# A change to a kernel

A Trainium2 kernel in raw Bass. Each change is traced through the code before it is run; then its result is given, and at the end why.

## The inputs

The reference program's inputs, by name, type and shape:

~~~text
x: float32 [32, 128, 128]
itok_B_0_8: int32 [32]
fside_Bx8_0: float32 [32, 8]
condB_sharedgateprob: float32 [32]
L0_cond_W1: float32 [10, 128, 32]
L0_cond_b1: float32 [10, 32]
L0_cond_W2: float32 [10, 32, 128]
L0_cond_b2: float32 [10, 128]
L0_cond_gamma: float32 [10, 128]
L0_cond_beta: float32 [10, 128]
L0_attn_W_in: float32 [4, 512, 128]
L0_attn_conv_w: float32 [4, 256, 4]
L0_attn_conv_b: float32 [4, 256]
L0_attn_W_x: float32 [4, 40, 256]
L0_attn_W_dt: float32 [4, 256, 8]
L0_attn_b_dt: float32 [4, 256]
L0_attn_A_log: float32 [4, 256, 16]
L0_attn_Dp: float32 [4, 256]
L0_attn_W_out: float32 [4, 128, 256]
L0_attn_ln_w: float32 [4, 128]
L0_attn_ln_b: float32 [4, 128]
L0_cond2_Wg: float32 [8, 128, 512]
L0_cond2_Wu: float32 [8, 128, 512]
L0_cond2_Wd: float32 [8, 512, 128]
L0_cond2_Sg: float32 [128, 512]
L0_cond2_Su: float32 [128, 512]
L0_cond2_Sd: float32 [512, 128]
L0_ffn_wg: float32 [128, 8]
L0_ffn_w_gate: float32 [8, 128, 512]
L0_ffn_w_down: float32 [8, 512, 128]
~~~

## The kernel

This version passes the check below. Parts that the changes do not touch are left out, as marked.

~~~python
import concourse.bass as bass
from concourse import mybir
from contextlib import ExitStack
NSEQ, T, D = 32, 128, 128
NL, DI, NS, NTAP = 4, 256, 16, 4
DTR = 8
NX = 2 * NS + DTR
G = 4
NG = NSEQ // G
TOK = G * T
NH = DI // 128
NIT = NL * NG
ADP, NLANG = 32, 10
NE, F, NF = 8, 512, 4
NE1 = NE + 1
# ... lines 16 to 19 left out
CR = 8
NDA, NHB, NGB, NDB = 4, 4, 4, 2
NK = NS // 2
NSTEP = NH * NK
ROUND = NG // 2
NPR = NS // 4
NST = NE1 * NF
# ... lines 27 to 32 stand in the diff
NXW = 3
# ... lines 34 to 52 stand in the diff
f32, bf16, i32, u32 = mybir.dt.float32, mybir.dt.bfloat16, mybir.dt.int32, mybir.dt.uint32
ALU, ACT, AX = mybir.AluOpType, mybir.ActivationFunctionType, mybir.AxisListType
ds = bass.ds
def setup_phase(nc, A, K, M):
    ctx = ExitStack()
    with ctx:
        def sb(name, shape, dt=f32):
            return ctx.enter_context(nc.sbuf_tensor(name, shape, dt))
        def sem(name):
            return ctx.enter_context(nc.semaphore(name))
# ... lines 63 to 74 left out
        rstd = sb("ad_rstd", [128, G])
# ... lines 76 to 80 left out
        psT = ctx.enter_context(nc.psum_tensor("ad_psT", [128, 512], f32))
# ... lines 82 to 84 left out
        cst, tapped, kept, xTd, xTc, hTd, hTc, summed = (sem(n) for n in ("cst", "tapped", "kept", "xTd", "xTc", "hTd", "hTc", "summed"))
# ... lines 86 to 158 left out
                        pool.tensor_scalar(diags[:, l, c, :], K["ident"][:, :], M["par"][:, l, 6 + c:7 + c], None, ALU.mult)
# ... lines 160 to 226 left out
                        ins = dve.scalar_tensor_tensor(out=K["h_res"][:, ds(g * G + q, 1), :].rearrange("p o d -> p (o d)"), in0=nrm[:, q, :], scalar=rstd[:, q:q + 1], in1=gb[p][:, q, 1, :], op0=ALU.mult, op1=ALU.add)
# ... lines 228 to 235 left out
def psw_uses():
    order = [("T", 0)] + [(what, 0) for what in PRE] + [("T", 1), ("x0", 1)]
    for i in range(NIT):
        for k in sorted(PE_AT):
            for what in PE_AT[k]:
                t = i + AHEAD[what]
                if 0 <= t < NIT:
                    order.append((what, t))
# ... lines 244 to 252 stand in the diff
    return s if i < RING0 else (s % NPR if (i - RING0) % 2 == 0 else NPR - 1 - s % NPR)
def spreads():
    held, last, count, plan = {}, {}, {}, []
    for i in range(NIT):
        for k in range(NSTEP):
# ... lines 258 to 266 left out
def wave_phase(nc, A, K, M, out):
    ctx = ExitStack()
    with ctx:
        def sb(name, shape, dt=f32):
            return ctx.enter_context(nc.sbuf_tensor(name, shape, dt))
        def ps(name, shape):
            return ctx.enter_context(nc.psum_tensor(name, shape, f32))
        def sem(name):
            return ctx.enter_context(nc.semaphore("m_" + name))
        wo, par, negA, xnT = (M[n] for n in ("wo", "par", "negA", "xnT"))
        h_res, ident, wbc = K["h_res"], K["ident"], K["wbc"]
# ... lines 278 to 283 left out
        stats = sb("stats", [128, G, 6])
# ... lines 285 to 291 stand in the diff
        soft = sb("soft", [128, NH, TOK])
        dtu = sb("dtu", [128, NH, TOK])
        xd = sb("xd", [64, TOK])
        yg = [sb(f"yg{p}", [128, NH, TOK]) for p in range(2)]
# ... lines 296 to 302 stand in the diff
        Bhi, Chi = (late[:, 2 * NPR * b:2 * NPR * (b + 1), :].rearrange("p (n s) t -> p n s t", s=2) for b in range(2))
        sg = late[:, 0:NSLG, :]
        xw = late[:, NSLG:NSLG + NXW, :]
        xin = late[:, NSLG + NXW, :].rearrange("p (q d) -> p q d", q=G)
        fwg, fwu = fw[:, 0:NXW, :], fw[:, NXW:2 * NXW, :]
        fwd = fw[:, 2 * NXW:3 * NXW, :].rearrange("p e (t d) -> p e t d", t=NF)
# ... lines 309 to 311 left out
        psG, psU = dB[1][:, 0, :], dB[1][:, 1, :]
        psT = [ps(f"psT{c}", [128, TOK]) for c in range(NH)]
        psD = psT[1]
# ... lines 315 to 318 left out
        (wcur_ld, wready, wfree, dbu, da, scan, prod, half, red, stat, moments, rs1, rs2, rstd_ok, centred, skipped, par_ok, kept_ok, exp_ok, ln_ok, dt_ok, dtu_ok, placed, silu_ok,
         ycopied, ygated, gave, moved, cleared, zero, zeroed, x_ld, x1_ok, x_st, gated, gfree, sg_ok, scaled, upped, acted, downed, sum_ok) = (sem(n) for n in names)
        b_ld, c_ld = ([sem(f"{n}_ld{j}") for j in range(NS // 2)] for n in "bc")
        g_ld, ud_ld = ([sem(f"{n}_ld{j}") for j in range(NXW)] for n in ("fg", "fud"))
# ... lines 323 to 338 left out
        def at_least(eng, sm, v):
            if v > 0:
                eng.wait_ge(sm, v)
# ... lines 342 to 351 left out
        with nc.Block() as block:
            @block.sync
            def _(sp):
# ... lines 355 to 379 left out
                def load_x(d):
                    if d == 0:
                        sp.wait_ge(prod, NSTEP * RING0)
                    at_least(sp, x1_ok, d)
                    sp.dma_start(xin, A["x"][G * d:G * (d + 1)].rearrange("b t d -> t b d")).then_inc(x_ld, 16)
# ... lines 385 to 387 left out
                def load_gate(a):
                    e = a % NE1
                    if a < NXW:
                        sp.wait_ge(moved, helped(NSTEP * NIT))
                        sp.wait_ge(zeroed, 16 * 2 * NE)
                    else:
                        sp.wait_ge(gated, use_g(NF * (a - NXW) + NF - 1) + 1)
                    sp.dma_start(fwg[:, a % NXW, :], A["Wg"][e] if e < NE else A["Sg"]).then_inc(g_ld[a % NXW], 16)
                def load_updown(a):
                    e = a % NE1
                    at_least(sp, downed, NF * (a - NXW + 1))
                    sp.dma_start(fwu[:, a % NXW, :], A["Wu"][e] if e < NE else A["Su"]).then_inc(ud_ld[a % NXW], 16)
                    sp.dma_start(fwd[:, a % NXW, :, :], (A["Wd"][e] if e < NE else A["Sd"]).rearrange("(t p) d -> p t d", p=128)).then_inc(ud_ld[a % NXW], 16)
# ... lines 401 to 406 left out
                for i in range(NIT):
                    for k in range(NSTEP):
                        if i + 1 < NIT and k == 9:
# ... lines 410 to 412 left out
                        if k == 10 and i + 2 < NIT:
                            weights(i + 2)
# ... lines 415 to 429 stand in the diff
                    pe.wait_ge(centred, t + 1)
                    at_least(pe, wfree, W["T", t])
                    for q in range(G):
                        ins = pe.transpose(psW[:, q * T:(q + 1) * T], xc[:, q, :], ident[:, :])
# ... lines 434 to 462 left out
                def project(t):
                    pe.wait_ge(ygated, NH * (t + 1))
                    pe.wait_ge(wfree, W["outT", t])
                    for c in range(NH):
                        ins = pe.matmul(psW[:, :], lhsT=wo[:, layer(t) * NH + c, :], rhs=yg[t % 2][:, c, :], start=(c == 0), stop=(c == NH - 1))
                    ins.then_inc(wready, 1)
                def turn_back(t):
                    pe.wait_ge(wfree, W["out", t])
                    pe.matmul(psW[:, :], lhsT=ident[:, :], rhs=flat(group(t)), start=True, stop=False)
                    for q in range(G):
                        ins = pe.matmul(psW[:, q * T:(q + 1) * T], lhsT=yg[t % 2][:, 0, q * T:(q + 1) * T], rhs=ident[:, :], start=False, stop=(q == G - 1))
                    ins.then_inc(wready, 1)
                def transpose_x(d):
                    pe.wait_ge(x1_ok, d + 1)
                    if d == 0:
                        pe.wait_ge(scan, NSTEP * (FIRST - 1))
                    at_least(pe, gfree, use_t(d))
                    for q in range(G):
                        ins = pe.transpose(psG[:, q * T:(q + 1) * T], h_res[:, G * d + q, :], ident[:, :])
                    ins.then_inc(gated, 1)
                def gate(n):
                    e, f = expert(n)
                    if f == 0:
                        pe.wait_ge(g_ld[e % NXW], 16 * (n // (NF * NXW) + 1))
                    pe.wait_ge(gfree, use_g(n))
                    pe.matmul(psG, lhsT=fwg[:, e % NXW, f * 128:(f + 1) * 128], rhs=flat(n // NST), start=True, stop=True).then_inc(gated, 1)
                def up(n):
                    e, f = expert(n)
                    if f == 0:
                        pe.wait_ge(ud_ld[e % NXW], 32 * (n // (NF * NXW) + 1))
                        pe.wait_ge(scaled, n // NF + 1)
                    at_least(pe, acted, n)
                    pe.matmul(psU, lhsT=fwu[:, e % NXW, f * 128:(f + 1) * 128], rhs=xw[:, e % NXW, :], start=True, stop=True).then_inc(upped, 1)
                def down(n):
                    e, f = expert(n)
# ... lines 498 to 504 stand in the diff
                        if not 0 <= t < NIT:
# ... lines 506 to 508 left out
                        if what == "outT":
                            project(t)
# ... lines 511 to 518 left out
                pre(1, "x0")
                for i in range(NIT):
# ... lines 521 to 541 stand in the diff
                    act.wait_ge(rstd_ok, t + 1)
                    if t > 0:
                        act.wait_ge(wready, W["T", t - 1] + 1)
                    for q in range(G):
                        ins = act.activation(xc[:, q, :], h_res[:, group(t) * G + q, :], ACT.Identity, scale=rstd[:, q:q + 1], bias=nmr[:, q:q + 1])
                    ins.then_inc(centred, 1)
                def pre(t, what):
                    c, p, lay = int(what[-1] == "1"), t % 2, layer(t)
                    if what == "params":
# ... lines 551 to 554 left out
                        act.activation(Acur[p][:, :], negA[:, lay, :], ACT.Copy).then_inc(par_ok, 1)
                        act.wait_ge(par_ok, t + 1)
                    if what == "norm":
                        act.wait_ge(wready, W["T", t] + 1)
                        act.activation(xnT[:, :, NTAP - 1:NTAP - 1 + T], psW[:, :].rearrange("p (q t) -> p q t", q=G), ACT.Identity,
                                       scale=parc[:, 0:1], bias=parc[:, 1:2]).then_inc(wfree, 1)
# ... lines 561 to 628 left out
                def place_gate(n):
                    act.wait_ge(gated, use_g(n) + 1)
                    if n == 0:
                        act.wait_ge(prod, NSTEP * RING0)
                    at_least(act, downed, n + 1 - NSLG)
                    act.activation(sg[:, n % NSLG, :], psG, ACT.Copy).then_inc(gfree, 1)
                def silu_gates(v):
                    act.wait_ge(gfree, use_g(NB * v + NB - 1) + 1)
                    lo = NB * v % NSLG
                    for a, b in ((lo, min(lo + NB, NSLG)), (0, lo + NB - NSLG)):
                        if b > a:
                            ins = act.activation(sg[:, a:b, :], sg[:, a:b, :], ACT.Silu)
                    ins.then_inc(sg_ok, 1)
                def place_sum(d):
                    act.wait_ge(downed, NST * (d + 1))
                    act.activation(flat(d), psD[:, :], ACT.Copy).then_inc(sum_ok, 1)
# ... lines 645 to 649 left out
                for i in range(NIT):
                    for k in range(NSTEP):
                        if k > 0 and assisted(i, k - 1):
# ... lines 653 to 665 stand in the diff
                                place_delta(i - 1)
                            if what == "added" and i > 0:
                                added(i - 1)
                            if what == "sums1" and i > 0:
# ... lines 670 to 672 left out
                            if what == "dtu1" and i < RING0:
# ... lines 674 to 676 left out
                            if what == "turn0" and i >= RING0:
                                place_dtu(i, 0)
# ... lines 679 to 688 stand in the diff
                    ins = dve.memset(dA[b][:, :, :, 0:1], 0.0)
                ins.then_inc(cleared, 1)
                dve.wait_ge(cleared, 1)
                def input_term(i, k):
                    n, c, s = NSTEP * i + k, k // NK, pair(i, k)
# ... lines 694 to 700 left out
                    dve.tensor_tensor(dB[b][:, :, :], (psT[c] if i < RING0 else psT[0])[:, :].unsqueeze(1).broadcast_to([128, 2, TOK]), tile(Blo, Bhi, slot(i, s)), ALU.mult).then_inc(dbu, 1)
# ... lines 702 to 725 left out
                def act_product(n):
                    dve.wait_ge(sg_ok, n // NB + 1)
                    dve.wait_ge(upped, n + 1)
                    dve.tensor_tensor(sg[:, n % NSLG, :], sg[:, n % NSLG, :], psU, ALU.mult).then_inc(acted, 1)
                for t in range(2):
                    statistics(t)
                for i in range(NIT):
                    for k in range(NSTEP):
                        if k == 6 and i + 2 < NIT:
                            statistics(i + 2)
                        input_term(i, k)
# ... lines 737 to 742 stand in the diff
                pool.wait_ge(zero, 1)
                pool.memset(zrow.rearrange("p (n d) -> p n d", d=RW)[:, :, D:D + 1], FAR).then_inc(zero, 1)
                def deviation(t):
# ... lines 746 to 750 left out
                    pool.tensor_tensor(rstd[:, :], vare[:, :], K["nhalf"][:, :], ALU.pow).then_inc(rs2, 1)
                    pool.wait_ge(rs2, t + 1)
                    pool.tensor_tensor(nmr[:, :], negm[:, :], rstd[:, :], ALU.mult).then_inc(rstd_ok, 1)
# ... lines 754 to 770 left out
                def weigh_states(i, k):
# ... lines 772 to 776 left out
                    if i >= FIRST and k in PAIRED:
                        ins.then_inc(half, 1)
                        pool.wait_ge(half, len(PAIRED) * (i - FIRST) + PAIRED.index(k) + 1)
                        ins = pool.tensor_tensor(gg[k % NGB][:, 0, :], gg[k % NGB][:, 0, :], gg[k % NGB][:, 1, :], ALU.add)
                    ins.then_inc(prod, 1)
                def add_x(d):
                    pool.wait_ge(x_ld, 16 * (d + 1))
                    pool.wait_ge(wfree, W["out", NL * ROUND - ROUND + d] + 1)
                    pool.tensor_tensor(residents(d), residents(d), xin, ALU.add).then_inc(x1_ok, 1)
                def scale(a):
                    d, e = a // NE1, a % NE1
                    pool.wait_ge(gfree, use_t(d) + 1)
                    at_least(pool, upped, NF * (a - NXW + 1))
                    pool.tensor_tensor(xw[:, e % NXW, :].rearrange("p (q t) -> p q t", q=G), residents(d), wbc[:, e, G * d:G * (d + 1)].unsqueeze(2).broadcast_to([128, G, T]), ALU.mult).then_inc(scaled, 1)
# ... lines 791 to 794 left out
                for i in range(NIT):
                    for k in range(NSTEP):
                        weigh_states(i, k)
# ... lines 798 to 804 stand in the diff
                        for what in POOL_AT.get(k, ()):
                            if what == "gate1" and i > 0:
                                gate(i - 1, 1)
                            if what == "gate0":
                                gate(i, 0)
                            if what == "rstd" and i + 2 < NIT:
                                deviation(i + 2)
                            if what == "dt" and i + 1 < NIT:
                                time_step(i + 1)
# ... lines 814 to 819 stand in the diff
        def sb(name, shape, dt=f32):
            return ctx.enter_context(nc.sbuf_tensor(name, shape, dt))
        def sem(name):
# ... lines 823 to 829 stand in the diff
        xin = [sb(f"xin{p}", [128, G, D]) for p in range(2)]
        x1g = [sb(f"x1g{p}", [128, G, D]) for p in range(2)]
        x1T = [sb(f"x1T{p}", [128, G, T]) for p in range(2)]
        xw = [sb(f"xw{b}", [128, G, T]) for b in range(NXW)]
        sg = [sb(f"sg{b}", [128, TOK]) for b in range(NSG)]
        ac = [sb(f"ac{b}", [128, TOK]) for b in range(NAC)]
# ... lines 836 to 845 left out
        bank = [ctx.enter_context(nc.psum_tensor(f"d_bank{b}", [128, 512], f32)) for b in range(8)]
        psG, psU, psD, psT, psM = bank[0:2], bank[2:4], bank[4], bank[5], bank[6:8]
        psL, psR, psN = psM[0][:, 0:G * NE], psM[0][:, 64:64 + 2 * G * NE], psT[:, 0:NE]
        names = "x_ld0 x_ld1 x1 trans xT scaled gated upped silued acted summed sum_ok logits tokens log_ok tok_ok".split()
        Q = {n: sem(n) for n in names}
        w_ld = [sem(f"w_ld{e}") for e in range(NE1)]
        wgu_ld = [sem(f"wgu_ld{e}") for e in range(NE1)]
        x1_ok, trans, xT_ok, scaled, gated, upped, silued, acted, summed, sum_ok, logits, tokens, log_ok, tok_ok = (
            Q[n] for n in ("x1 trans xT scaled gated upped silued acted summed sum_ok logits tokens log_ok tok_ok").split())
        x_ld = [Q["x_ld0"], Q["x_ld1"]]
        x_st, scat = K["x_st"], K["scat"]
        chain, made, built, diff_ok, exp_ok, masked, ranked, slots_ok, counted = (
            sem(n) for n in "chain made built diff_ok exp_ok masked ranked slots_ok counted".split())
        NCHAIN = 25
# ... lines 860 to 884 stand in the diff
                for p in range(2):
                    sp.dma_start(K["ewg"][p][:, :], A["w_gate"][p]).then_inc(K["ew_ld"][p], 16)
# ... lines 887 to 893 stand in the diff
                    n += 1
                    ins.then_inc(made, 1)
# ... lines 896 to 905 stand in the diff
                    pool.wait_ge(tok_ok, CR + g + 1)
                    pool.wait_ge(slots_ok, CR + g + 1)
                    for q in range(G):
# ... lines 909 to 915 stand in the diff
                for e in range(NE):
                    pool.memset(rank[:, e:e + 1], float(NE - e))
# ... lines 918 to 921 left out
                for p in range(2):
                    pool.memset(tok[p][:, :, D:RW], 0.0)
# ... lines 924 to 926 left out
                pool.tensor_copy(tid[:, :], tid_i[:, :])
# ... lines 928 to 934 stand in the diff
                        if e == 6:
                            scatter(2 * h)
# ... lines 937 to 948 stand in the diff
                def down(h, r):
# ... lines 950 to 959 stand in the diff
                        pe.wait_ge(sum_ok, CR + g - NDF + 1)
                    at_least(pe, log_ok, CR + g)
                    at_least(pe, slots_ok, CR + g)
                    for q in range(G):
                        ins = pe.matmul(psL[:, q * NE:(q + 1) * NE], lhsT=h_res[:, G * g + q, :], rhs=K["wr"][:, :], start=True, stop=True)
                    ins.then_inc(logits, 1)
# ... lines 966 to 968 left out
                    ins.then_inc(tokens, 1)
                def ranks(g):
                    pe.wait_ge(built, 1)
                    pe.wait_ge(masked, CR + g + 1)
                    pe.matmul(psR, lhsT=tri[:, :], rhs=m12[:, :, :, :].rearrange("p q c e -> p (q c e)"), start=True, stop=False)
# ... lines 974 to 993 stand in the diff
                        for g in posts(h, r, 0):
                            post(g)
                        for g in posts(h, r, 9):
# ... lines 997 to 1003 stand in the diff
                ranks(NG - 1)
# ... lines 1005 to 1014 stand in the diff
                    p = g % 2
                    act.wait_ge(tokens, CR + g + 1)
                    at_least(act, scat[p], 64 * (g - p))
                    act.activation(tok[p][:, :, 0:D], psM[1][:, :].rearrange("p (q d) -> p q d", q=G), ACT.Copy).then_inc(tok_ok, 1)
# ... lines 1019 to 1027 stand in the diff
                        for g in posts(h, r, 8):
                            ratio(g)
                        act.wait_ge(gated, CR + n + 1)
                        at_least(act, acted, CR + n + 1 - NSG)
                        act.activation(sg[r % NSG][:, :], psG[r % 2][:, :], ACT.Silu).then_inc(silued, 1)
                        if h + 1 < NDT and r == 14:
                            copy_x(h + 1)
                    act.wait_ge(summed, CR + NST * (h + 1))
                    act.activation(sums(NDF + h).rearrange("p q d -> p (q d)"), psD[:, :], ACT.Copy).then_inc(sum_ok, 1)
                tokens_out(NG - 1)
# ... lines 1038 to 1045 stand in the diff
                def over_e(v):
                    return v[:, :].unsqueeze(2).broadcast_to([128, G, NE])
                def over_q(v):
# ... lines 1049 to 1057 stand in the diff
                    dve.tensor_copy(lg[:, :, :].rearrange("p q e -> p (q e)"), psL).then_inc(log_ok, 1)
                def choose(g, n, c, vals, best):
                    link(dve.tensor_reduce(best[:, :], vals[:, :, :], AX.X, ALU.max), g, n + 1)
                    link(dve.tensor_tensor(eq[:, :, :], vals[:, :, :], over_e(best), ALU.is_equal), g, n + 2)
                    link(dve.tensor_tensor(score[:, :, :], eq[:, :, :], rank[:, :].unsqueeze(1).broadcast_to([128, G, NE]), ALU.mult), g, n + 3)
                    link(dve.tensor_reduce(keep[:, :], score[:, :, :], AX.X, ALU.max), g, n + 4)
                    link(dve.tensor_tensor(m12[:, :, c, :], score[:, :, :], over_e(keep), ALU.is_equal), g, n + 5)
                def first_choice(g):
                    dve.wait_ge(built, 1)
                    dve.wait_ge(log_ok, CR + g + 1)
# ... lines 1068 to 1070 left out
                def second_choice(g):
                    choose(g, 6, 1, l2, mx2)
                    dve.tensor_tensor(diff[:, :], mx2[:, :], mx1[:, :], ALU.subtract).then_inc(diff_ok, 1)
                def count(g):
# ... lines 1075 to 1077 left out
                    dve.tensor_tensor(cnt[:, G, :, :], cnt[:, G - 1, :, :], m12[:, G - 1, :, :], ALU.add).then_inc(masked, 1)
                def weigh(g):
                    p = g % 2
                    dve.wait_ge(exp_ok, CR + g + 1)
# ... lines 1082 to 1087 left out
                def slots(g):
                    p = g % 2
                    pr = psR.rearrange("p (q c e) -> p q c e", q=G, c=2)
                    dve.wait_ge(ranked, CR + g + 1)
                    dve.tensor_scalar(far[:, :, :, :], pr, float(CAP), FAR, ALU.is_ge, ALU.mult)
                    link(dve.tensor_tensor(place[:, :, :, :], pr, over_q(sgn), ALU.mult), g, 21)
                    link(dve.tensor_tensor(place[:, :, :, :], place[:, :, :, :], over_q(base), ALU.add), g, 22)
                    link(dve.tensor_tensor(place[:, :, :, :], place[:, :, :, :], far[:, :, :, :], ALU.add), g, 23)
# ... lines 1096 to 1104 stand in the diff
                        for g in posts(h, r, 2):
                            logits_out(g)
                        for g in posts(h, r, 3):
                            first_choice(g)
# ... lines 1109 to 1116 left out
                        dve.wait_ge(silued, CR + n + 1)
                        dve.wait_ge(upped, CR + n + 1)
                        at_least(dve, summed, CR + n + 1 - NAC)
                        dve.tensor_tensor(ac[r % NAC][:, :], sg[r % NSG][:, :], psU[r % 2][:, :], ALU.mult).then_inc(acted, 1)
# ... lines 1121 to 1128 left out
                dve.tensor_tensor(K["first"][:, :, :], row[:, :].unsqueeze(1).broadcast_to([128, NE, NCH]), psN.unsqueeze(2).broadcast_to([128, NE, NCH]), ALU.is_lt)
def sparse_phase(nc, A, K, out):
    ctx = ExitStack()
    with ctx:
        def sb(name, shape, dt=f32):
            return ctx.enter_context(nc.sbuf_tensor(name, shape, dt))
        def sem(name):
            return ctx.enter_context(nc.semaphore("e_" + name))
        NHT = CAP // 512
        HC = NCH // NHT
# ... lines 1139 to 1144 left out
        bank = [ctx.enter_context(nc.psum_tensor(f"e_bank{b}", [128, 512], f32)) for b in range(8)]
        psT, psH, psE = bank[0:2], bank[2:6], bank[6:8]
        x_ld = [sem("x_ld0"), sem("x_ld1")]
        picked, homed, weighted, trans, copied, upped, gelud, downed, evac, added = (
            sem(n) for n in "picked homed weighted trans copied upped gelud downed evac added".split())
        tokens = out.rearrange("b t d -> (b t) d")
        def at_least(eng, sm, v):
            if not (isinstance(v, int) and v <= CR):
                eng.wait_ge(sm, v)
# ... lines 1154 to 1157 left out
        with nc.Block() as block:
            @block.sync
            def _(sp):
                for p in range(2):
                    sp.wait_ge(K["scat"][p], 16 * 2 * NSEQ // 2)
                for e in range(NE):
# ... lines 1164 to 1168 left out
                    for c in range(2):
                        sp.dma_start(dx[c][p][:, :, :], A["disp"][c, e].rearrange("(n p) d -> p n d", p=128)).then_inc(x_ld[p], 16)
# ... lines 1171 to 1177 stand in the diff
                    if e > 0:
# ... lines 1179 to 1184 left out
                pool.wait_ge(added, 16 * NCH * NE)
            @block.tensor
            def _(pe):
                for sm in (trans, upped, downed):
                    pe.sem_inc(sm, CR)
                def up(e, p, j, c):
                    h = NHT * e + c
                    if c == 0:
                        pe.wait_ge(w_ld[p], 32 * (j + 1))
                    pe.wait_ge(picked, CR + h + 1)
                    at_least(pe, copied, CR + h - 1)
                    for q in range(4):
                        ins = pe.transpose(psT[c][:, q * 128:(q + 1) * 128], dx[1][p][:, 4 * c + q, 0:D], K["ident"][:, :])
                    ins.then_inc(trans, 1)
                    pe.wait_ge(copied, CR + h + 1)
                    for f in range(NF):
                        at_least(pe, gelud, CR + NF * (h - 1) + f + 1)
                        pe.matmul(psH[f][:, :], lhsT=wg[p][:, f * 128:(f + 1) * 128], rhs=dT[c][:, :], start=True, stop=True).then_inc(upped, 1)
                def down(e, p, c):
                    h = NHT * e + c
                    pe.wait_ge(gelud, CR + NF * (h + 1))
                    at_least(pe, evac, CR + h - 1)
                    for q in range(4):
                        for f in range(NF):
                            ins = pe.matmul(psE[c][:, q * 128:(q + 1) * 128], lhsT=ht[c][:, f, q * 128:(q + 1) * 128], rhs=wd[p][:, f, :], start=(f == 0), stop=(f == NF - 1))
                    ins.then_inc(downed, 1)
# ... lines 1211 to 1228 left out
            def _(dve):
# ... lines 1230 to 1232 left out
                def pick(e, c):
                    p, at = e % 2, slice(HC * c, HC * (c + 1))
# ... lines 1235 to 1245 left out
                for e in range(NE):
# ... lines 1247 to 1258 left out
                    for c in range(NHT):
                        h = NHT * e + c
                        at = slice(HC * c, HC * (c + 1))
                        dve.wait_ge(downed, CR + h + 1)
                        dve.tensor_tensor(eos[p][:, at, :], psE[c][:, :].rearrange("p (q d) -> p q d", q=HC),
                                          dx[1][p][:, at, D + 2].unsqueeze(2).broadcast_to([128, HC, D]), ALU.mult).then_inc(evac, 1)
def mega(nc, A, out):
    ctx = ExitStack()
    with ctx:
        def sb(c, name, shape, dt=f32):
            return c.enter_context(nc.sbuf_tensor(name, shape, dt))
        K = {
            "h_res": sb(ctx, "h_res", [128, NSEQ, D]),
            "ident": sb(ctx, "ident", [128, 128]),
            "eps": sb(ctx, "eps", [128, G]),
            "nhalf": sb(ctx, "nhalf", [128, G]),
            "x_st": [ctx.enter_context(nc.semaphore(f"x_st{p}")) for p in range(2)],
            "scat": [ctx.enter_context(nc.semaphore(f"scat{p}")) for p in range(2)],
            "ew_ld": [ctx.enter_context(nc.semaphore(f"ew_ld{p}")) for p in range(2)],
# ... lines 1278 to 1283 stand in the diff
                "wo": sb(c2, "wo", [128, NL * NH, D]),
# ... lines 1285 to 1294 left out
            K["first"] = sb(c5, "first", [128, NE, NCH], i32)
# ... lines 1296 to 1333 left out
~~~

## The check

Each version is built for the chip and then run in the instruction-level simulator with its race detector on. The run must end, and the outputs must be finite and agree with the reference within bounds. A version can fail by a data race, a semaphore race, a deadlock, NaN or inf, wrong values, a read of memory that it has not written, or a refusal by the build. The simulator fills memory that was never written with NaN and refuses most reads of bytes that still belong to an earlier tile.

## Change 1, to the kernel above

~~~diff
--- before.py
+++ after.py
@@ -27,6 +27,7 @@
 NB = NE1
 NDF = NG // 2
 NDT = NG - NDF
+NSTR = NDF * NST + NB
 FIRST = NL * ROUND - 1
 RING0 = FIRST - 2
 NSLG = NB + 3
@@ -34,19 +35,19 @@
 PRE = ("x0", "x1", "z0", "z1", "bcdt", "dt0", "dt1")
 AHEAD = {"x0": 2, "x1": 1, "z0": 1, "z1": 1, "bcdt": 1, "dt0": 1, "dt1": 1, "outT": -1, "out": -1, "T": 2}
 PE_AT = {0: ["x1"], 1: ["z0"], 2: ["z1"], 4: ["bcdt"], 6: ["dt0"], 7: ["dt1"], 8: ["outT"], 9: ["out"], 12: ["T"], 14: ["x0"]}
-SUM_FIRST = (1, 2, 3, 4, 5, 6, 7, 9, 10, 11, 12, 13, 14, 15)
-ACT_AT = {1: ["params", "dtu1", "norm"], 2: ["turn0"], 4: ["sums1", "x0"], 5: ["x1"], 6: ["z0"], 7: ["z1", "silu"], 10: ["bcdt", "turn1"], 11: ["dt0"],
+SUM_FIRST = (7, 15)
+ACT_AT = {1: ["params", "dtu1", "norm"], 2: ["turn0"], 4: ["sums1", "x0"], 5: ["x1"], 6: ["z0"], 7: ["z1", "silu"], 8: ["bcdt"], 10: ["turn1"], 11: ["dt0"],
           12: ["sums0", "dt1", "softplus"], 13: ["outT"], 14: ["added"], 15: ["centre", "dtu0"]}
 GIVEN = {4: 0, 9: 5, 13: 8}
-POOL_AT = {3: ["gate1"], 6: ["rstd"], 10: ["dt"], 11: ["dtu"], 12: ["gate0"]}
-G_AT = [-8, -7, -6, -5, -4, -3, -2, 0, 1]
-C_AT = [-3, -2, -1, 0, 1, 2, 3, 5, 6]
-U_AT = [5, 7, 9, 10, 12, 13, 15, 17, 19]
-V_AT = [7, 9, 10, 12, 13, 15, 17, 19, 21]
-D_AT = [9, 9, 10, 12, 13, 15, 17, 19, 21]
-T_AT = 4
+POOL_AT = {1: ["gate1"], 6: ["rstd"], 10: ["dt"], 11: ["dtu"], 12: ["gate0"]}
+G_AT = [-11, -9, -7, -6, -5, -4, -2, 0, 1]
+C_AT = [-5, -3, -2, -1, 0, 1, 3, 5, 7]
+U_AT = [5, 7, 9, 11, 13, 15, 17, 19, 20]
+V_AT = [7, 9, 11, 13, 15, 17, 19, 20, 21]
+D_AT = [9, 10, 12, 14, 16, 18, 20, 21, 22]
+T_AT, X_AT = 3, 9
 P_SUM = 11
-PAIRED = [0, 1, 2, 5, 7, 8, 9, 13, 14, 15]
+PAIRED = [0, 2, 3, 5, 7, 8, 9, 13, 14, 15]
 LNEXP = "natural_log_exp_and_others"
 FAR = 65536.0
 RW = D + 4
@@ -244,9 +245,9 @@
     order += [("outT", NIT - 1), ("out", NIT - 1)]
     return {use: n for n, use in enumerate(order)}
 def stream(at, i, k):
-    return [NB * v + m for v in range(NDF * NF) for m in range(NB) if NSTEP * (FIRST + v) + at[m] == NSTEP * i + k]
+    return [NB * v + m for v in range(NDF * NF + 1) for m in range(NB) if NSTEP * (FIRST + v) + at[m] == NSTEP * i + k]
 def openings(at, i, k, lead):
-    return [n // NF for n in range(NDF * NST) if n % NF == 0 and NSTEP * (FIRST + n // NB) + at[n % NB] - lead == NSTEP * i + k]
+    return [n // NF for n in range(NSTR) if n % NF == 0 and NSTEP * (FIRST + n // NB) + at[n % NB] - lead == NSTEP * i + k]
 def pair(i, k):
     return k if k < NK else (k - NK if i < RING0 else NSTEP - 1 - k)
 def slot(i, s):
@@ -285,7 +286,7 @@
         mv = sb("mv", [128, G, 2])
         vare, rstd, negm, nmr = (sb(n, [128, G]) for n in ("vare", "rstd", "negm", "nmr"))
         spare = sb("spare", [128, 1])
-        xc = sb("xc", [128, G, D])
+        xc = K["part"][:, :].rearrange("p (q d) -> p q d", q=G)
         u = [sb(f"u{p}", [128, NH, TOK]) for p in range(2)]
         sz = [sb(f"sz{p}", [128, NH, TOK]) for p in range(2)]
         dt = [sb(f"dt{p}", [128, NH, G, T]) for p in range(2)]
@@ -296,7 +297,7 @@
         Blo = sb("Blo", [128, NPR, 2, TOK])
         Clo = sb("Clo", [128, NPR, 2, TOK])
         late = sb("late", [128, 4 * NPR, TOK])
-        fw = sb("fw", [128, 3 * NXW, F])
+        fw = K["fw"]
         dA = [sb(f"dA{b}", [128, 2, G, T]) for b in range(NDA)]
         hh = [sb(f"hh{b}", [128, 2, TOK]) for b in range(NHB)]
         gg = [sb(f"gg{b}", [128, 2, TOK]) for b in range(NGB)]
@@ -415,15 +416,20 @@
                         if k in (1, 5) and 1 <= i <= NE:
                             clear(2 * (i - 1) + k // 5)
                         d = (i - (FIRST - 1)) // NF
-                        if i % NF == (FIRST - 2) % NF and 0 <= d + 1 < NDF and k == 0:
+                        if i % NF == (FIRST - 2) % NF and 0 <= d + 1 <= NDF and k == 0:
                             load_x(d + 1)
-                        if i % NF == (FIRST - 1) % NF and 0 <= d < NDF and k == 4:
+                        if i % NF == (FIRST - 1) % NF and 0 <= d <= NDF and k == 4:
                             store_x(d)
                         for a in openings(G_AT, i, k, 10):
                             load_gate(a)
                         for a in openings(U_AT, i, k, 10):
                             load_updown(a)
-                sp.wait_ge(zeroed, 16 * 2 * NE)
+                a = NSTR // NF + 1
+                load_gate(a)
+                load_updown(a)
+                for b in (a - 1, a):
+                    sp.wait_ge(g_ld[b % NXW], 16 * (b // NXW + 1))
+                    sp.wait_ge(ud_ld[b % NXW], 32 * (b // NXW + 1))
             @block.tensor
             def _(pe):
                 def transposes(t):
@@ -498,7 +504,7 @@
                     pe.wait_ge(acted, n + 1)
                     if n % NST == 0:
                         at_least(pe, sum_ok, n // NST)
-                    pe.matmul(psD[:, :], lhsT=fwd[:, e % NXW, f, :], rhs=sg[:, n % NSLG, :], start=(n % NST == 0), stop=(n % NST == NST - 1)).then_inc(downed, 1)
+                    pe.matmul(psD[:, :], lhsT=fwd[:, e % NXW, f, :], rhs=sg[:, n % NSLG, :], start=(n % NST == 0), stop=(n % NST == NST - 1 or n == NSTR - 1)).then_inc(downed, 1)
                 def work(i, k):
                     for what in PE_AT.get(k, ()):
                         t = i + AHEAD[what]
@@ -521,21 +527,28 @@
                     for k in range(NSTEP):
                         if k in SUM_FIRST:
                             sum_states(i, k)
-                        for n in stream(D_AT, i, k):
-                            down(n)
                         for n in stream(U_AT, i, k):
                             up(n)
-                        if k == T_AT and i >= FIRST - 1 and (i - FIRST + 1) % NF == 0 and (i - FIRST + 1) // NF < NDF:
+                        if k == T_AT and i >= FIRST - 1 and (i - FIRST + 1) % NF == 0:
                             transpose_x((i - FIRST + 1) // NF)
                         for n in stream(G_AT, i, k):
                             gate(n)
                         work(i, k)
+                        for n in stream(D_AT, i, k):
+                            down(n)
                         if k % NK == 0:
                             skip(i, k // NK)
                         if k not in SUM_FIRST:
                             sum_states(i, k)
-                project(NIT - 1)
-                turn_back(NIT - 1)
+                for k in range(NSTEP):
+                    for n in stream(U_AT, NIT, k):
+                        up(n)
+                    for n in stream(D_AT, NIT, k):
+                        down(n)
+                    if k == 2:
+                        project(NIT - 1)
+                    if k == 4:
+                        turn_back(NIT - 1)
             @block.scalar
             def _(act):
                 def centre(t):
@@ -653,13 +666,16 @@
                             move_given(i, k - 1)
                         for n in stream(C_AT, i, k):
                             place_gate(n)
-                        if k == T_AT + 5 and i >= FIRST - 1 and (i - FIRST + 1) % NF == 0 and (i - FIRST + 1) // NF < NDF:
+                        if k == X_AT and i >= FIRST - 1 and (i - FIRST + 1) % NF == 0:
                             place_x((i - FIRST + 1) // NF)
                         if k == P_SUM and i > FIRST and (i - FIRST) % NF == 0:
                             place_sum((i - FIRST) // NF - 1)
                         for what in ACT_AT.get(k, ()):
                             if i + 1 < NIT:
                                 pre(i + 1, what)
+                            if what == "silu" and i + 1 == NIT:
+                                silu_gates(i - FIRST)
+                                act.preload_act_table_set(LNEXP)
                             if what == "centre" and i + 2 < NIT:
                                 centre(i + 2)
                             if what == "outT" and i > 0:
@@ -679,10 +695,11 @@
                             if what == "turn1" and i >= RING0:
                                 place_dtu(i, 1)
                         decay(i, k)
-                place_sum(NDF - 1)
                 copy_sums(NIT - 1, 1)
                 place_delta(NIT - 1)
                 added(NIT - 1)
+                act.wait_ge(downed, NSTR)
+                act.activation(K["part"][:, :], psD[:, :], ACT.Copy).then_inc(sum_ok, 1)
             @block.vector
             def _(dve):
                 for b in range(NDA):
@@ -737,6 +754,9 @@
                         scan_step(i, k)
                         for n in stream(V_AT, i, k):
                             act_product(n)
+                for k in range(NSTEP):
+                    for n in stream(V_AT, NIT, k):
+                        act_product(n)
             @block.gpsimd
             def _(pool):
                 pool.memset(zrow, 0.0).then_inc(zero, 1)
@@ -798,7 +818,7 @@
                         for a in GIVEN:
                             if GIVEN[a] == k and assisted(i, a):
                                 give(i, a)
-                        if k == 1 and i >= FIRST - 1 and (i - FIRST + 1) % NF == 0 and (i - FIRST + 1) // NF < NDF:
+                        if k == 1 and i >= FIRST - 1 and (i - FIRST + 1) % NF == 0:
                             add_x((i - FIRST + 1) // NF)
                         for a in openings(U_AT, i, k, 2):
                             scale(a)
@@ -814,6 +834,9 @@
                             if what == "dtu" and i + 1 < NIT:
                                 time_input(i + 1)
                 gate(NIT - 1, 1)
+                for k in range(NSTEP):
+                    for a in openings(U_AT, NIT, k, 2):
+                        scale(a)
 def dense_phase(nc, A, K, out):
     ctx = ExitStack()
     with ctx:
@@ -823,7 +846,7 @@
             return ctx.enter_context(nc.semaphore("d_" + name))
         NSG, NAC = 3, 3
         DLAG = 2
-        P_AT = (DLAG + 1, DLAG + 17)
+        P_AT = [(10, 23)] + [(DLAG + 1, DLAG + 17)] * (NDT - 1)
         wbc, h_res, ident = K["wbc"], K["h_res"], K["ident"]
         wgu = sb("wgu", [128, NE1, 2, F])
         wdn = sb("wdn", [128, NE1, NF, D])
@@ -860,25 +883,40 @@
         def at_least(eng, sm, v):
             if not (isinstance(v, int) and v <= CR):
                 eng.wait_ge(sm, v)
+        fw = K["fw"]
+        fwd = fw[:, 2 * NXW:3 * NXW, :].rearrange("p e (t d) -> p e t d", t=NF)
+        kept = {(0, e): (NDF * NE1 + e) % NXW for e in (NB // NF, NB // NF + 1)}
+        def first(h):
+            return NB if h == 0 else 0
+        def gate_w(h, e, f):
+            at = slice(f * 128, (f + 1) * 128)
+            return fw[:, kept[h, e], at] if (h, e) in kept else wgu[:, e, 0, at]
+        def up_w(h, e, f):
+            at = slice(f * 128, (f + 1) * 128)
+            return fw[:, NXW + kept[h, e], at] if (h, e) in kept else wgu[:, e, 1, at]
+        def down_w(h, e, f):
+            return fwd[:, kept[h, e], f, :] if (h, e) in kept else wdn[:, e, f, :]
+        def x_of(h):
+            return h_res[:, G * NDF:G * (NDF + 1), :] if h == 0 else x1T[h % 2][:, :, :]
         def posts(h, r, at):
-            return [2 * h + j for j in range(2) if 2 * h + j < NG - 1 and r == P_AT[j] + at]
+            return [2 * h + j for j in range(2) if 2 * h + j < NG - 1 and r == P_AT[h][j] + at]
         def sums(g):
             return h_res[:, G * g:G * (g + 1), :]
         with nc.Block() as block:
             @block.sync
             def _(sp):
                 def load_x(h):
-                    at_least(sp, x1_ok, CR + h - 1)
+                    at_least(sp, x1_ok, CR + h - 2)
                     sp.dma_start(xin[h % 2][:, :, :], A["x"][(NDF + h) * G:(NDF + h + 1) * G].rearrange("b t d -> t b d")).then_inc(x_ld[h % 2], 16)
-                load_x(0)
-                for e in range(NE1):
+                for e in [a % NE1 for a in range(NB // NF + 2, NB // NF + 2 + NE1)]:
                     sp.dma_start(wgu[:, e, 0, :], A["Wg"][e] if e < NE else A["Sg"]).then_inc(wgu_ld[e], 16)
                     sp.dma_start(wgu[:, e, 1, :], A["Wu"][e] if e < NE else A["Su"]).then_inc(wgu_ld[e], 16)
                     sp.dma_start(wdn[:, e, :, :], (A["Wd"][e] if e < NE else A["Sd"]).rearrange("(t p) d -> p t d", p=128)).then_inc(w_ld[e], 16)
-                    if e == 1:
+                    if e == NB // NF + 3:
                         load_x(1)
-                for h in range(NDT):
-                    sp.wait_ge(x1_ok, CR + h + 1)
+                load_x(2)
+                for h in range(1, NDT):
+                    sp.wait_ge(x1_ok, CR + h)
                     sp.dma_start(out[(NDF + h) * G:(NDF + h + 1) * G].rearrange("b t d -> t b d"), x1g[h % 2][:, :, :]).then_inc(x_st[h % 2], 16)
                     if h + 2 < NDT:
                         load_x(h + 2)
@@ -887,7 +925,7 @@
                     sp.dma_start(K["ewd"][p][:, :, :], A["w_down"][p].rearrange("(t p) d -> p t d", p=128)).then_inc(K["ew_ld"][p], 16)
             @block.gpsimd
             def _(pool):
-                pool.sem_inc(scaled, CR)
+                pool.sem_inc(scaled, CR + NB // NF)
                 n = 0
                 def link(ins):
                     nonlocal n
@@ -896,10 +934,10 @@
                     pool.wait_ge(made, n)
                 def scale(h, e):
                     m = NE1 * h + e
-                    if e == 0:
-                        pool.wait_ge(xT_ok, CR + h + 1)
-                    at_least(pool, upped, CR + NF * (m - NXW) + NF)
-                    pool.tensor_tensor(xw[m % NXW][:, :, :], x1T[h % 2][:, :, :],
+                    if e == 0 and h > 0:
+                        pool.wait_ge(xT_ok, CR + h)
+                    at_least(pool, upped, CR + max(NF * (m - NXW) + NF, NB if m - NXW >= NB // NF else 0))
+                    pool.tensor_tensor(xw[m % NXW][:, :, :], x_of(h),
                                        wbc[:, e, G * (NDF + h):G * (NDF + h + 1)].unsqueeze(2).broadcast_to([128, G, T]), ALU.mult).then_inc(scaled, 1)
                 def scatter(g):
                     p = g % 2
@@ -909,7 +947,7 @@
                         for c in range(2):
                             pool.indirect_dma_start(A["disp"].rearrange("c e s d -> (c e s) d"), bass.IndirectOffsetOnAxis(ap=idx[p][:, q, c:c + 1], axis=0),
                                                     tok[p][:, q, :], None, bounds_check=2 * NSLOT - 1, oob_is_err=False).then_inc(scat[p], 16)
-                for e in range(NXW):
+                for e in range(NB // NF, NB // NF + NXW):
                     scale(0, e)
                 link(pool.memset(ones[:, :], 1.0))
                 link(pool.affine_select(out=tri[:, :], in_=ones[:, :], compare_op=ALU.is_gt, fill=0.0, base=0, pattern=[[1, 128]], channel_multiplier=-1))
@@ -928,7 +966,7 @@
                 pool.tensor_copy(row[:, :], row_i[:, :]).then_inc(built, 1)
                 for h in range(NDT):
                     for e in range(NE1):
-                        if h > 0 or e >= NXW:
+                        if h > 0 or e >= NB // NF + NXW:
                             scale(h, e)
                         if e == 1 and h > 0:
                             scatter(2 * h - 1)
@@ -937,12 +975,14 @@
                 scatter(NG - 1)
             @block.tensor
             def _(pe):
-                for sm in (trans, gated, upped, summed, logits, tokens, ranked):
+                for sm in (trans, logits, tokens, ranked):
                     pe.sem_inc(sm, CR)
+                for sm in (gated, upped, summed):
+                    pe.sem_inc(sm, CR + NB)
                 def transpose_x(h):
                     p = h % 2
-                    pe.wait_ge(x1_ok, CR + h + 1)
-                    at_least(pe, xT_ok, CR + h)
+                    pe.wait_ge(x1_ok, CR + h)
+                    at_least(pe, xT_ok, CR + h - 1)
                     for q in range(G):
                         ins = pe.transpose(psT[:, q * T:(q + 1) * T], x1g[p][:, q, :], ident[:, :])
                     ins.then_inc(trans, 1)
@@ -950,10 +990,12 @@
                     n = NST * h + r
                     if r == 0:
                         at_least(pe, sum_ok, CR + h)
-                    if h == 0 and r % NF == 0:
+                    if h == 0 and r == first(0):
+                        pe.matmul(psD[:, :], lhsT=ident[:, :], rhs=K["part"][:, :], start=True, stop=False)
+                    if h < 2 and r % NF == 0 and (h, r // NF) not in kept:
                         pe.wait_ge(w_ld[r // NF], 16)
                     pe.wait_ge(acted, CR + n + 1)
-                    ins = pe.matmul(psD[:, :], lhsT=wdn[:, r // NF, r % NF, :], rhs=ac[r % NAC][:, :], start=(r == 0), stop=(r == NST - 1))
+                    ins = pe.matmul(psD[:, :], lhsT=down_w(h, r // NF, r % NF), rhs=ac[r % NAC][:, :], start=(r == 0), stop=(r == NST - 1))
                     ins.then_inc(summed, 1)
                 def post(g):
                     if g >= NDF:
@@ -974,20 +1016,20 @@
                     pe.matmul(psR, lhsT=ones[:, :], rhs=cnt[:, 0:G, :, :].rearrange("p q c e -> p (q c e)"), start=False, stop=True).then_inc(ranked, 1)
                 def body(h):
                     p = h % 2
-                    for r in range(NST):
+                    for r in range(first(h), NST):
                         n = NST * h + r
                         e, f = r // NF, r % NF
-                        if r == 0:
-                            pe.wait_ge(xT_ok, CR + h + 1)
-                        if h == 0 and f == 0:
+                        if h > 0 and r == 0:
+                            pe.wait_ge(xT_ok, CR + h)
+                        if h < 2 and f == 0 and (h, e) not in kept:
                             pe.wait_ge(wgu_ld[e], 32)
                         at_least(pe, silued, CR + n - 1)
-                        pe.matmul(psG[r % 2][:, :], lhsT=wgu[:, e, 0, f * 128:(f + 1) * 128], rhs=x1T[p][:, :, :], start=True, stop=True).then_inc(gated, 1)
-                        if f == 0:
+                        pe.matmul(psG[r % 2][:, :], lhsT=gate_w(h, e, f), rhs=x_of(h), start=True, stop=True).then_inc(gated, 1)
+                        if f == 0 or r == first(h):
                             pe.wait_ge(scaled, CR + NE1 * h + e + 1)
                         at_least(pe, acted, CR + n - 1)
-                        pe.matmul(psU[r % 2][:, :], lhsT=wgu[:, e, 1, f * 128:(f + 1) * 128], rhs=xw[(NE1 * h + e) % NXW][:, :, :], start=True, stop=True).then_inc(upped, 1)
-                        if r >= DLAG:
+                        pe.matmul(psU[r % 2][:, :], lhsT=up_w(h, e, f), rhs=xw[(NE1 * h + e) % NXW][:, :, :], start=True, stop=True).then_inc(upped, 1)
+                        if r >= first(h) + DLAG:
                             down(h, r - DLAG)
                         if h + 1 < NDT and r == 12:
                             transpose_x(h + 1)
@@ -997,7 +1039,6 @@
                             ranks(g)
                     for r in range(NST - DLAG, NST):
                         down(h, r)
-                transpose_x(0)
                 for h in range(NDT):
                     body(h)
                 post(NG - 1)
@@ -1005,10 +1046,11 @@
                 pe.matmul(psN, lhsT=ones[:, :], rhs=cnt[:, G, 0, :], start=True, stop=True).then_inc(counted, 1)
             @block.scalar
             def _(act):
-                for sm in (xT_ok, silued, sum_ok, tok_ok, exp_ok):
+                for sm in (xT_ok, sum_ok, tok_ok, exp_ok):
                     act.sem_inc(sm, CR)
+                act.sem_inc(silued, CR + NB)
                 def copy_x(h):
-                    act.wait_ge(trans, CR + h + 1)
+                    act.wait_ge(trans, CR + h)
                     at_least(act, upped, CR + NST * (h - 1))
                     act.activation(x1T[h % 2][:, :, :].rearrange("p q t -> p (q t)"), psT[:, :], ACT.Copy).then_inc(xT_ok, 1)
                 def tokens_out(g):
@@ -1019,9 +1061,8 @@
                 def ratio(g):
                     act.wait_ge(diff_ok, CR + g + 1)
                     act.activation(e2[:, :], diff[:, :], ACT.Exp).then_inc(exp_ok, 1)
-                copy_x(0)
                 for h in range(NDT):
-                    for r in range(NST):
+                    for r in range(first(h), NST):
                         n = NST * h + r
                         for g in posts(h, r, 3):
                             tokens_out(g)
@@ -1038,8 +1079,9 @@
                 ratio(NG - 1)
             @block.vector
             def _(dve):
-                for sm in (x1_ok, acted, log_ok, chain, diff_ok, masked, slots_ok):
+                for sm in (x1_ok, log_ok, chain, diff_ok, masked, slots_ok):
                     dve.sem_inc(sm, CR)
+                dve.sem_inc(acted, CR + NB)
                 def link(ins, g, n):
                     ins.then_inc(chain, 1)
                     dve.wait_ge(chain, CR + NCHAIN * g + n)
@@ -1049,9 +1091,10 @@
                     return v[:, :, :].unsqueeze(1).broadcast_to([128, G, 2, NE])
                 def residual(h):
                     p = h % 2
-                    at_least(dve, trans, CR + h - 1)
-                    at_least(dve, x_st[p], 8 * (h - p))
-                    dve.wait_ge(x_ld[p], 8 * (h - p + 2))
+                    at_least(dve, trans, CR + h - 2)
+                    if h > 2:
+                        dve.wait_ge(x_st[p], 16 * ((h - 1) // 2))
+                    dve.wait_ge(x_ld[p], 16 * ((h + 1) // 2))
                     dve.tensor_tensor(x1g[p][:, :, :], xin[p][:, :, :], h_res[:, G * (NDF + h):G * (NDF + h + 1), :], ALU.add).then_inc(x1_ok, 1)
                 def logits_out(g):
                     dve.wait_ge(logits, CR + g + 1)
@@ -1096,9 +1139,8 @@
                     link(dve.tensor_tensor(place[:, :, :, :], place[:, :, :, :], m12[:, :, :, :], ALU.mult), g, 24)
                     link(dve.tensor_reduce(dest[:, :, :], place[:, :, :, :], AX.X, ALU.add), g, 25)
                     dve.tensor_copy(idx[p][:, :, :], dest[:, :, :]).then_inc(slots_ok, 1)
-                residual(0)
                 for h in range(NDT):
-                    for r in range(NST):
+                    for r in range(first(h), NST):
                         n = NST * h + r
                         if h + 1 < NDT and r == 4:
                             residual(h + 1)
@@ -1171,7 +1213,7 @@
             @block.gpsimd
             def _(pool):
                 for p in range(2):
-                    pool.wait_ge(K["x_st"][p], 16 * NDT // 2)
+                    pool.wait_ge(K["x_st"][p], 16 * (p + 1))
                 for e in range(NE):
                     p = e % 2
                     pool.wait_ge(homed, e + 1)
@@ -1278,6 +1320,8 @@
             "wbc": sb(ctx, "wbc", [128, NE1, NSEQ]),
             "sgp": sb(ctx, "sgp", [128, NSEQ]),
             "wr": sb(ctx, "wr", [128, NE]),
+            "part": sb(ctx, "part", [128, TOK]),
+            "fw": sb(ctx, "fw", [128, 3 * NXW, F]),
         }
         with ExitStack() as c2:
             M = {
~~~

### Trace

1. Hunks in order.
   - Constants: NSTR = 4·36+9 = 153; the SUM_FIRST, ACT, POOL, G, C, U, V and D schedules; X_AT; PAIRED.
   - `stream` gains v = 16; `openings` runs to NSTR.
   - `xc` becomes a view of K["part"]; `fw` becomes K["fw"].
   - Wave sync: load_x and store_x to d = 4, a final load a = 39, closing waits on g_ld and ud_ld.
   - Wave tensor: `stop` at n = 152, `down` moved after `work`, tail loop for i = NIT.
   - Wave scalar: place_x to d = 4, silu at the last i, psD copied to `part`.
   - Wave vector and gpsimd: tail loops, add_x(4), scale.
   - Dense: P_AT per h, `first`, `kept`, `gate_w`/`up_w`/`down_w`, `x_of`; h = 0 starts at r = 9; shifted counts on x1_ok, xT_ok, trans, gated, upped, summed, silued, acted, scaled; the h = 0 prologue calls transpose_x(0), copy_x(0), residual(0) removed.
   - Sparse: x_st wait.
   - mega: new `part` and `fw`.

2. Stream counts. v runs 0..16, so n reaches 9·16+8 = 152, which is NSTR−1. The base step of v = 16 is i = 31; V_AT up to 21 and D_AT up to 22 spill into i = 32, and the tail loops on tensor and vector issue them. G_AT and C_AT end at 1 and 7, so they need no tail. For `scale`, U_AT−2 reaches 18 and Pool has a tail. n = 152 is a = 38, expert 2, f = 0. The work handed over is therefore experts 0, 1 and one quarter of expert 2, which matches `first(0)` = NB = 9.

3. Kept weights. NB // NF = 2, so `kept` is {(0,2): 38%3 = 2, (0,3): 39%3 = 0}. The final `load_gate(39)` writes slot 0 with expert 3 after gate 147 by `use_g(NF * (a - NXW) + NF - 1) + 1`. `load_updown(39)` waits downed 4·37 = 148, the last use of a = 36. Closing waits: slot 2 has loads 2, 5, ..., 38, thirteen, and 16·13 is asked; slot 0 has fourteen, and 16·14 is asked. These agree.

4. add_x(4) at i = 30, k = 1: `pool.wait_ge(wfree, W["out", NL * ROUND - ROUND + d] + 1)` gives W["out",16], while the natural last layer of group 4 is t = 28. Can Pool overtake `added(28)`? That write is issued by scalar at i = 29, k = 14. The next psW use is T(31), and tensor does `at_least(pe, wfree, W["T", t])`, which needs the release of out(28). Scalar's norm at i = 30, k = 1 waits wready of T(31) before `decay(30, 1)`. If Pool's step (30,1) waits for the matching scan, the order is transitive. That wait is in lines 772 to 776, left out, so this remains probable rather than proved.

5. psD in the wave. place_sum(3) falls at i = 31, k = 11, since (31−15)%4 = 0 and 16//4−1 = 3. down(144) waits sum_ok 4 at i = 31, k = 10; the scalar instruction it needs waits for downs only up to n = 143, issued at i = 31, k = 6. No cycle. The last copy into `part` waits downed 153. The older `xc` contents were last read by T(31), whose wready the norm already awaited.

6. Dense counters. gated, upped, summed, silued and acted start at 8+9 = 17. At n = 9 the consumers wait CR+n+1 = 18, the first real increment. At n = 11, `at_least(pe, silued, CR + n - 1)` asks 18, freeing bank psG[1] used by r = 9. scaled starts at 10; scale(0,2) makes 11 = CR+2+1. For m = 5 the upped wait is CR+12, past expert 2, and slots 5%3 and 2%3 agree.

7. The sum is seeded by `lhsT=ident[:, :], rhs=K["part"][:, :], start=True`, then the down at r = 9 has `start=(r == 0)` false, so it accumulates. The Trainium skill's PSUM page says a matmul without the first flag adds where the bits are set, and the seed sets them. This closes.

8. Removed prologue: who makes x1, the transpose and x1T for h = 1?
   - Tensor: `if h + 1 < NDT and r == 12:` gives transpose_x(1) during h = 0; r = 12 lies in range(9, 36), so it is issued.
   - Scalar: `r == 14` gives copy_x(1); 14 lies in the range.
   - Vector: `for r in range(first(h), NST):` followed by `if h + 1 < NDT and r == 4:` and `residual(h + 1)`. For h = 0 the range is 9..35, and r = 4 is not in it.

   Is residual(1) called anywhere else? `residual(0)` before the loop is deleted with nothing put there. The only printed call left is the one guarded by r == 4. Lines 1109 to 1116 are unchanged and left out; the earlier version already issued residual(1) at h = 0, r = 4, so a second call there would have doubled it. residual is thus issued only at h = 1 (for 2) and h = 2 (for 3).

9. Following the count. Vector starts x1_ok with `dve.sem_inc(sm, CR)`, value 8. Tensor, at h = 0, r = 12, after issuing gate, up and down(0, 10), enters transpose_x(1), whose first line is `pe.wait_ge(x1_ok, CR + h)`, so 9. The next possible increment is residual(2) at vector's h = 1, r = 4. To reach it vector must finish h = 0, including r = 13, where it does `dve.wait_ge(upped, CR + n + 1)`, asking 22. Tensor has given upped 17 plus four (r = 9..12), 21, and it issues r = 13 only after the blocked transpose.

   Tensor waits on x1_ok from vector, and vector waits on upped from tensor. The cycle does not depend on timing. Scalar stalls too: copy_x(1) waits trans 9, and r = 13 needs gated 22. Sync's first store waits x1_ok 9.

10. Remaining places. x_st: stores for h = 1, 2, 3 give p1 32 and p0 16, matching `16 * (p + 1)`. x_ld for residual(1) would ask 16·1 on p = 1, consistent with load_x(1). P_AT for h = 0 puts g = 1 at r = 23; the printed offsets reach 9, so r = 32, inside 35; offsets in the left-out vector lines cannot be judged. SBUF growth in the dense phase is 2 KiB + 18 KiB per partition; the total cannot be formed.

11. Weighing. The certain fault is the lost residual(1): the h = 0 loop begins at 9 but its trigger stays at r = 4. It stops the dense phase at tensor's r = 12 on every schedule. The wave-phase concern in step 4 is only possible and has a transitive order. The forecast is a hang in the dense phase, before any output check.

Verdict before the run: it deadlocks (chance of passing: 3 in 100).

### Result

The version deadlocked.

~~~text
DeadlockException: Deadlock detected!
simulate(): machine quiescent with 41 timeline(s) still parked — deadlock:
  core 0 I-18104: parked on SemWait { wait: SyncWait { sync_type: semaphore, id: 196, ant_name: Some("d_x1"), wait_mode: sem_ge_imm, wait_value: Some(9), wait_reg: None }, receive_overhead_ns: 0 }
  core 0 I-18164: parked on SemWait { wait: SyncWait { sync_type: semaphore, id: 201, ant_name: Some("d_upped"), wait_mode: sem_ge_imm, wait_value: Some(24), wait_reg: None }, receive_overhead_ns: 35 }
  core 0 I-18475: parked on SemWait { wait: SyncWait { sync_type: semaphore, id: 196, ant_name: Some("d_x1"), wait_mode: sem_ge_imm, wait_value: Some(9), wait_reg: None }, receive_overhead_ns: 29 }
[cut]
~~~

## Trying a fix

Steps 8 and 9 found this. Both `d_x1` waits for 9, I-18104 and I-18475, need the missing `residual(1)`; `d_upped` 24 fits Pool's `scale(0, 6)`, stalled behind tensor. The message is cut. Vector must issue `residual(1)` before its own `silued` wait at r = 13, so that tensor's r = 12 can go on; the printed triggers 12 and 14 are reachable.

~~~diff
--- before.py
+++ after.py
@@ -1143,5 +1143,5 @@
                     for r in range(first(h), NST):
                         n = NST * h + r
-                        if h + 1 < NDT and r == 4:
+                        if h + 1 < NDT and r == max(4, first(h)):
                             residual(h + 1)
                         for g in posts(h, r, 2):
~~~

At h = 0 the trigger becomes r = 9, so `residual(1)` waits only for `x_ld[1]` at 16, which sync's unconditional `load_x(1)` supplies, and raises `x1_ok` to 9 before `transpose_x(1)` needs it. Later passes keep r = 4, and each residual runs once. No space is added. The remaining risk is a second fault past this point, such as left-out vector post offsets above 12 after P_AT 23, or wrong values from the handover. Chance of passing: 85 in 100.

The patched version passed the check.

The run confirms that reaching `residual(1)` at r = 9 removes the deadlock and that no second fault hid behind it in the simulator; the patched version was not run on a chip. The patch cures the fault and gives up nothing of the change. By the printed waits, a `residual(1)` call before vector's loop, where `residual(0)` stood, is another place (not run). The numbers in the try hold. No run tested the change's other hunks alone.

## Why change 1 failed

The deciding rule is in the code: a wait for a count needs an increment that can still be reached, and a trigger inside a loop gives one only if the loop's range contains it. In the earlier kernel h = 0 started at r = 0, so the unchanged r == 4 was met. The same wait would hang a chip (not run).

The trace in hindsight. The forecast was right. Step 8 decided it, with the count in step 9.

Step 5 is false in "down(144) waits sum_ok 4 at i = 31, k = 10": D_AT[0] is 9, so it is k = 9; sum_ok 4 and the conclusion stand.

Step 9 is false in "vector waits on upped from tensor": in the printed order `dve.wait_ge(silued, CR + n + 1)` comes first, asking 22 with 21 given. Scalar likewise stops at gated 22 in r = 13, before the copy_x(1) that the step names. The cycle passes through scalar.

Step 4 rested on left-out lines 772 to 776, step 10 partly on left-out vector lines. Since the patched version changes only the trigger and passes, the simulator met no fault there. The trace established no second fault.

To carry over. When a loop's first trip is moved to a later start, check every `r ==` trigger inside it on each engine against the new range, and match each wait on the triggered semaphore to an increment that can still be reached.
